# A change to a kernel

A Trainium2 kernel in raw Bass. Each change is traced through the code before it is run; then its result is given, and at the end why.

## The inputs

From the reference program:

~~~python
kernel_name = 'mk_adj_resnorm_d2_adj_r2_9dc927'
~~~

The reference program's inputs, by name, type and shape:

~~~text
x: float32 [4096, 128]
adj: float32 [4096, 4096]
L0_gnn_gat_W: float32 [3, 128, 128]
L0_gnn_gat_a: float32 [3, 256, 1]
L0_gnn_edge_Wih: float32 [384, 128]
L0_gnn_edge_Whh: float32 [384, 128]
L0_gnn_edge_bih: float32 [384]
L0_gnn_edge_bhh: float32 [384]
L0_gnn_node_Wih: float32 [384, 128]
L0_gnn_node_Whh: float32 [384, 128]
L0_gnn_node_bih: float32 [384]
L0_gnn_node_bhh: float32 [384]
L1_gnn_W: float32 [128, 128]
~~~

## The kernel

This version passes the check below. Parts that the changes do not touch are left out, as marked.

~~~python
from contextlib import ExitStack
import numpy as np
import concourse.bass as bass
from concourse import mybir
from concourse.alu_op_type import AluOpType as ALU
F32 = mybir.dt.float32
F32R = mybir.dt.float32r
BF16 = mybir.dt.bfloat16
I32 = mybir.dt.int32
ACT = mybir.ActivationFunctionType
AX_X = mybir.AxisListType.X
P = 128
N = 4096
H = 128
HEADS = 3
TILES = N // P
CHUNK = 512
CHUNKS = N // CHUNK
ROWS = CHUNK // P
GROUP = 4
GROUPS = TILES // GROUP
QUARTERS = 4
# ... lines 23 to 31 left out
    def sbuf(name, shape, dtype=F32):
        return stack.enter_context(nc.sbuf_tensor(name, shape, dtype))
    def psum(name, shape, dtype=F32):
        return stack.enter_context(nc.psum_tensor(name, shape, dtype))
    def semaphore(name):
        return stack.enter_context(nc.semaphore(name))
    return sbuf, psum, semaphore
def wait(engine, semaphore, count):
    if not isinstance(count, int) or count > 0:
        engine.wait_ge(semaphore, count)
# ... lines 42 to 45 left out
def score_phase(nc, io, dram, x_rows):
    with ExitStack() as stack:
        sbuf, psum, semaphore = memory(nc, stack)
        RING = 4
        x_high = sbuf("p0_x_high", [P, TILES, H], F32R)
        x_low = sbuf("p0_x_low", [P, TILES, H], F32R)
        x_cols = sbuf("p0_x_cols", [H, N])
# ... lines 53 to 62 left out
        low = sbuf("p0_low", [P, 2, ROWS, GROUP, P], F32R)
# ... lines 64 to 67 left out
        sums = sbuf("p0_sums", [P, 2, CHUNK])
# ... lines 69 to 109 left out
        def _(sync):
# ... lines 111 to 114 left out
            sync.dma_start(x_rows[:], io["x"].rearrange("(t p) h -> p t h", p=P)).then_inc(in_x_rows, 16)
            def load_chunk(c):
                for g in range(GROUPS):
                    slot = g % RING
                    wait(sync, parts_ready, GROUPS * c + g - RING + 1)
# ... lines 120 to 127 left out
            sync.dma_start(dram["flag"], flag[:]).then_inc(out_flag, 16)
            sync.wait_ge(out_flag, 16)
        @block.scalar
        def _(act):
            def load_diag(c, half):
                act.dma_start(diag[:, half], io["diag_row"][:, bass.ds(c * CHUNK, CHUNK)]
                              .broadcast_to([P, CHUNK])).then_inc(in_diag[half], 16)
            def raw_scores(c, half):
                act.wait_ge(scores_summed, c + 1)
                wait(act, scores_ready, c - 1)
                nc.scalar.copy(raw[:, half], ps_scores[0:SCORES, :]).then_inc(raw_ready, 1)
# ... lines 139 to 147 left out
            def chunk(c, half, former, last):
                for g in range(GROUPS):
                    slot, n = g % RING, GROUPS * c + g
                    act.wait_ge(in_adj[slot], 16 * (GROUPS // RING * c + g // RING + 1))
                    wait(act, group_done, n - RING + 1)
                    nc.scalar.copy(high[:, slot], adj_t[:, slot]).then_inc(high_ready, 1)
                    nc.scalar.activation(signs[:, slot], adj_t[:, slot], ACT.Sign).then_inc(signs_ready, 1)
                    if former and g == 5:
                        raw_scores(c - 1, 1 - half)
                    if former and g == 7:
                        store(c - 1, 1 - half, last)
# ... lines 159 to 161 left out
            nc.scalar.copy(wa[:], ps_setup[:, 0:SCORES]).then_inc(wa_ready, 1)
            act.wait_ge(in_x_rows, 16)
            for q in range(QUARTERS):
                part = slice(q * TILES // QUARTERS, (q + 1) * TILES // QUARTERS)
                nc.scalar.copy(x_high[:, part], x_rows[:, part]).then_inc(x_high_ready, 1)
# ... lines 167 to 177 left out
            for half in range(2):
                act.wait_ge(out_sums[half], 16 * CHUNKS // 2)
                act.wait_ge(out_scores[half], 16 * CHUNKS // 2)
        @block.vector
        def _(dve):
# ... lines 183 to 188 left out
            for at in (NEG_DIAG, POS_DIAG):
                nc.vector.tensor_copy(wa_placed[:, at:at + SCORES], wa[:]).then_inc(wa_ready, 1)
            for q in range(QUARTERS):
                part = slice(q * TILES // QUARTERS, (q + 1) * TILES // QUARTERS)
                dve.wait_ge(x_high_ready, q + 1)
                nc.vector.tensor_tensor(x_low[:, part], x_rows[:, part], x_high[:, part].bitcast(F32),
                                        ALU.subtract).then_inc(x_low_ready, 1)
# ... lines 196 to 199 left out
            source = u[:]
            for s in range(SPLITS):
# ... lines 202 to 204 left out
                if s < SPLITS - 1:
                    dve.wait_ge(u_step, 2 * s + 2)
                    nc.vector.tensor_tensor(rest[:, s], source, part, ALU.subtract).then_inc(u_step, 1)
                    dve.wait_ge(u_step, 2 * s + 3)
                    source = rest[:, s]
# ... lines 210 to 223 left out
            def neighbour_sums(c, half, i):
                nc.vector.tensor_tensor(diag_x[:], diag[:, half], x_cols[:, bass.ds(c * CHUNK, CHUNK)],
                                        ALU.mult).then_inc(diag_x_ready, 1)
# ... lines 227 to 235 left out
            def final_scores(c, half, i):
                dve.wait_ge(raw_ready, c + 1)
                wait(dve, out_scores[half], 16 * i)
                nc.vector.scalar_tensor_tensor(scores[:, half], raw[:, half], ALPHA, raw[:, half],
                                               ALU.mult, ALU.min).then_inc(scores_ready, 1)
            def chunk(c, half, i, former):
                d, d_half, d_i = c - 1, 1 - half, i if half else i - 1
                for g in range(GROUPS):
                    slot, n = g % RING, GROUPS * c + g
                    dve.wait_ge(high_ready, n + 1)
                    wait(dve, group_done, n - 1)
                    nc.vector.tensor_tensor(low[:, g % 2], adj_t[:, slot], high[:, slot].bitcast(F32),
                                            ALU.subtract)
                    dve.wait_ge(signs_ready, n + 1)
                    nc.vector.tensor_scalar(negative[:, g % 2], signs[:, slot], 0.0, None, ALU.is_lt) \
                      .then_inc(parts_ready, 1)
                    if former and g == 1:
                        diag_scores(d, d_half, d_i)
                    if former and g == 2:
                        mask_sums(d, d_half)
                    if former and g == 3:
                        neighbour_sums(d, d_half, d_i)
                    if former and g == 4:
                        count_negative(d, d_half)
                    if former and g == 6:
                        final_scores(d, d_half, d_i)
# ... lines 262 to 274 left out
            dve.wait_ge(most_ready, CHUNKS)
            nc.vector.tensor_reduce(flag[:], most[:], AX_X, ALU.max).then_inc(flag_ready, 1)
        @block.tensor
        def _(pe):
# ... lines 279 to 296 left out
            def chunk(c, half, former):
                wait(pe, sums_ready, c - 1)
                wait(pe, terms_ready, c - 1)
                nc.tensor.matmul(ps_diag[half][:], wa_placed[:], x_cols[:, bass.ds(c * CHUNK, CHUNK)],
                                 start=True, stop=True).then_inc(diag_summed, 1)
                for g in range(GROUPS):
                    slot = g % RING
                    pe.wait_ge(parts_ready, GROUPS * c + g + 1)
                    for k in range(GROUP):
                        t = g * GROUP + k
                        first, final = t == 0, t == TILES - 1
                        adj_high, adj_low = high[:, slot, :, k, :], low[:, g % 2, :, k, :]
                        nc.tensor.matmul(ps_sums[half][:], x_high[:, t, :], adj_high, start=first, stop=False)
                        nc.tensor.matmul(ps_sums[half][:], x_high[:, t, :], adj_low, start=False, stop=False)
                        nc.tensor.matmul(ps_sums[half][:], x_low[:, t, :], adj_high, start=False, stop=final)
                        nc.tensor.matmul(ps_masks[half][NEG:NEG + PARTS, :], u_parts[:, t, :],
                                         negative[:, g % 2, :, k, :], start=first, stop=final)
                        last = nc.tensor.matmul(ps_masks[half][SIGNED:SIGNED + PARTS, :], u_parts[:, t, :],
                                                signs[:, slot, :, k, :], start=first, stop=final)
                    last.then_inc(group_done, 1)
                    if former and g == 2:
                        score_sum(c - 1, 1 - half)
# ... lines 319 to 324 left out
def attention_phase(nc, io, dram, x_rows):
    with ExitStack() as stack:
        sbuf, psum, semaphore = memory(nc, stack)
        STAGES = QUARTERS
        RING = 4
# ... lines 330 to 340 left out
        support = sbuf("p1_support", [P, H])
        support_t = sbuf("p1_support_t", [H, 2, P])
        stage = sbuf("p1_stage", [P, STAGES, QUARTER])
        with ExitStack() as plain:
            place, _, _ = memory(nc, plain)
# ... lines 346 to 360 left out
        in_const = semaphore("p1_in_const")
# ... lines 362 to 369 left out
        in_adj = [semaphore(f"p1_in_adj{i}") for i in range(RING)]
# ... lines 371 to 376 left out
        att_ready = semaphore("p1_att_ready")
        turned = semaphore("p1_turned")
# ... lines 379 to 394 left out
        def _(sync):
            def load_any(t):
                wait(sync, weighted_ready, HEADS * GROUPS * t)
                sync.dma_start(any_rows[:], io["adj"][bass.ds(t * P, P), :]).then_inc(in_any_rows, 16)
# ... lines 399 to 410 left out
            def load_turned(t, g):
                slot = g % RING
                wait(sync, weighted_ready, GROUPS * t + g - RING + 1)
# ... lines 414 to 424 left out
            sync.dma_start(neg_e[:, 0, :], dram["scores"][0:1, :].broadcast_to([P, N])).then_inc(in_e[0], 16)
            sync.dma_start(flag[:], dram["flag"]).then_inc(in_flag, 16)
            sync.dma_start(identity[:], io["identity"]).then_inc(in_const, 16)
            sync.dma_start(w[:], io["w"]).then_inc(in_const, 16)
# ... lines 429 to 433 left out
            with sync.If(negative > 0):
# ... lines 435 to 438 left out
                sync.dma_start(any_off_diag[:], io["off_diagonal"]).then_inc(in_any_const, 16)
# ... lines 440 to 452 left out
        def _(pool):
            pool.wait_ge(in_const, 32)
            nc.gpsimd.tensor_scalar(big_diag[:], identity[:], BIG, None, ALU.mult).then_inc(big_diag_ready, 1)
            pool.wait_ge(big_diag_ready, 1)
            def mask_tile(t, slot):
                wait(pool, masked, QUARTERS * HEADS * (t - 1))
                for q in range(QUARTERS):
                    wait_apart(pool, in_stage[q], 16 * (t + 1), passed)
                    nc.gpsimd.tensor_scalar(absent[:, slot, q * QUARTER:(q + 1) * QUARTER], stage[:, q],
                                            0.0, BIG, ALU.is_le, ALU.mult).then_inc(quarter_masked, 1)
                pool.wait_ge(quarter_masked, QUARTERS * (t + 1))
                own = absent[:, slot, bass.ds(t * P, P)]
                nc.gpsimd.tensor_tensor(own, own, big_diag[:], ALU.add).then_inc(absent_ready, 1)
# ... lines 466 to 473 left out
            def pair(i, first, last):
                for slot in range(2):
                    t = 2 * i + slot
                    if not last:
                        mask_tile(t + 2, slot)
                    if not (first and slot == 0):
                        add_heads(t - 1)
# ... lines 481 to 496 left out
        def _(act):
            def sum_rows(t, q):
                act.wait_ge(in_stage[q], 16 * (t + 1))
                wait(act, rows_summed, QUARTERS * t + q)
                nc.scalar.activation(spare[:], stage[:, q], ACT.Copy,
                                     accum_out=row_parts[:, q, bass.ds(t, 1)]).then_inc(rows_summed, 1)
            def exponentiate(t, slot, h):
# ... lines 504 to 506 left out
                nc.scalar.activation(att[:, slot, h, :], att[:, slot, h, :], ACT.Exp,
                                     bias=least[:, slot, h, QUARTERS - 1:QUARTERS], scale=-1.0,
                                     accum_out=total[:, slot, h:h + 1]).then_inc(att_ready, 1)
            def exponentiate_any(t):
                for h in range(HEADS):
# ... lines 512 to 514 left out
                    nc.scalar.activation(any_att[:, 0], any_att[:, 0], ACT.Exp, bias=least[:, 0, h, 0:1],
                                         scale=-1.0, accum_out=total[:, 0, h:h + 1]).then_inc(att_ready, 1)
            def scale_heads(t, slot, parts=GROUPS):
# ... lines 518 to 523 left out
                for h in range(HEADS):
                    last = nc.scalar.activation(by_head[:, h], ps_support[:, h * P:(h + 1) * P], ACT.Copy,
                                                scale=inverse[:, slot, 1, h:h + 1])
# ... lines 527 to 535 left out
            def pair(i, first, last):
                for slot in range(2):
                    t = 2 * i + slot
                    before, attend = not (first and slot == 0), not (last and slot)
                    if before:
                        scale_heads(t - 1, 1 - slot)
                    for h in range(HEADS):
                        if attend:
                            exponentiate(t + 1, 1 - slot, h)
                        if h < HEADS - 1 and not last:
                            sum_rows(t + 2, 2 * h)
                            sum_rows(t + 2, 2 * h + 1)
                    if before:
                        store_support(t - 1, 1 - slot, i - 1 + slot)
            act.wait_ge(in_flag, 16)
            negative = act.value_load(flag[0:1, 0:1], min_val=0, max_val=N)
            with act.If(negative > 0):
# ... lines 553 to 559 left out
                act.dma_start(dram["row_parts"], row_parts[:]).then_inc(out_rows, 16)
                act.wait_ge(out_rows, 16)
                act.wait_ge(out_support[0], 16 * TILES)
            with act.Else():
# ... lines 564 to 576 left out
                act.dma_start(dram["row_parts"], row_parts[:]).then_inc(out_rows, 16)
# ... lines 578 to 581 left out
        def _(dve):
            def mask_scores(t, slot, k):
# ... lines 584 to 587 left out
                if h == 0:
                    wait_apart(dve, turned, GROUPS * (t - 2) + GROUPS // QUARTERS * (q + 1), passed)
# ... lines 590 to 592 left out
                nc.vector.tensor_tensor_reduce(
                    out=att[:, slot, h, cut], in0=absent[:, slot, cut], in1=neg_e[:, h, cut],
                    scale=1.0, scalar=least[:, slot, h, q - 1:q] if q else 3e38,
                    op0=ALU.add, op1=ALU.min, accum_out=least[:, slot, h, q:q + 1]).then_inc(masked, 1)
            def weigh(t, g):
                n = GROUPS * t + g
                slot = g % RING
                dve.wait_ge(turned, n + 1)
                dve.wait_ge(in_adj[slot], 16 * (GROUPS // RING * t + g // RING + 1))
# ... lines 602 to 606 left out
            def invert(t, slot, former=1):
                dve.wait_ge(att_ready, HEADS * (t + 1))
                wait(dve, by_head_ready, t - former)
# ... lines 610 to 614 left out
            def mask_any(t):
# ... lines 616 to 622 left out
                for h in range(HEADS):
                    dve.wait_ge(in_any_e, 32 * (HEADS * t + h + 1))
                    wait(dve, turned, GROUPS * (HEADS * t + h))
# ... lines 626 to 639 left out
                    for g in range(GROUPS):
                        m = GROUPS * (HEADS * t + h) + g
                        dve.wait_ge(turned, m + 1)
# ... lines 643 to 649 left out
            def pair(i, last):
                for slot in range(2):
                    t = 2 * i + slot
                    for g in range(GROUPS):
                        weigh(t, g)
                        if g == 0:
                            invert(t, slot)
                        for k in range(AHEAD + PER_TILE * g // GROUPS, AHEAD + PER_TILE * (g + 1) // GROUPS):
                            if k < PER_TILE and not (last and slot):
                                mask_scores(t + 1, 1 - slot, k)
                            elif k >= PER_TILE and not last:
                                mask_scores(t + 2, slot, k - PER_TILE)
# ... lines 662 to 670 left out
            with dve.Else():
                def mask_first(t):
                    for q in range(QUARTERS):
                        dve.wait_ge(in_stage[q], 16 * (t + 1))
                        nc.vector.tensor_scalar(absent[:, t, q * QUARTER:(q + 1) * QUARTER], stage[:, q],
                                                0.0, BIG, ALU.is_le, ALU.mult).then_inc(first_masked, 1)
# ... lines 677 to 679 left out
                    nc.vector.tensor_tensor(own, own, big_diag[:], ALU.add).then_inc(first_masked, 1)
# ... lines 681 to 694 left out
        def _(pe):
            pe.wait_ge(in_const, 32)
            def turn(t, slot, g):
                n = GROUPS * t + g
                if g == 0:
                    pe.wait_ge(att_ready, HEADS * (t + 1))
                wait(pe, weighted_ready, n - 1)
                for k in range(GROUP):
                    c = g * GROUP + k
                    for h in range(HEADS):
                        last = nc.tensor.transpose(ps_att[g % 2][:, k, h, :],
                                                   att[:, slot, h, c * P:(c + 1) * P], identity[:])
                last.then_inc(turned, 1)
# ... lines 708 to 728 left out
            def any_tile(t):
                for h in range(HEADS):
# ... lines 731 to 733 left out
                    for g in range(GROUPS):
# ... lines 735 to 740 left out
                        last.then_inc(turned, 1)
# ... lines 742 to 750 left out
            def pair(i, first, last):
                for slot in range(2):
                    t = 2 * i + slot
                    for g in range(GROUPS):
                        if g < GROUPS - 1:
                            turn(t, slot, g + 1)
                        elif not (last and slot):
                            turn(t + 1, 1 - slot, 0)
                        gather(t, g)
                        if not (first and slot == 0):
                            if g == 0:
                                project(t - 1)
                            if g == 5:
                                turn_support(t - 1)
            pe.wait_ge(in_flag, 16)
            negative = pe.value_load(flag[0:1, 0:1], min_val=0, max_val=N)
            with pe.If(negative > 0):
                any_tile(0)
                with pe.Fori(1, TILES) as t:
                    any_tile(t)
            with pe.Else():
                turn(0, 0, 0)
                pair(0, True, False)
                with pe.Fori(1, TILES // 2 - 1) as i:
                    pair(i, False, False)
                pair(TILES // 2 - 1, False, True)
                project(TILES - 1)
                turn_support(TILES - 1)
def update_phase(nc, io, dram, x_rows, out):
    with ExitStack() as stack:
# ... lines 781 to 788 stand in the diff
        bias_half = sbuf("p2_bias_half", [H, CELLS, GATES])
        bias_state_half = sbuf("p2_bias_state_half", [H, CELLS, GATES])
        identity = sbuf("p2_identity", [P, P])
        diag = sbuf("p2_diag", [P, TILES])
        mixed = sbuf("p2_mixed", [P, TILES, H])
        stats = sbuf("p2_stats", [P, TILES, nc.vector.BN_STATS_DIM])
        moments = sbuf("p2_moments", [P, TILES, 2])
        row_parts = sbuf("p2_row_parts", [P, QUARTERS, TILES])
        row_sum = sbuf("p2_row_sum", [P, 3, TILES])
        roots = sbuf("p2_roots", [P, 2, TILES])
        inverse = sbuf("p2_inverse", [P, 2, TILES])
        variance = sbuf("p2_variance", [P, TILES])
        RING = 4
        scaled_high = sbuf("p3_scaled_high", [P, TILES, H], F32R)
        scaled_low = sbuf("p3_scaled_low", [P, TILES, H], F32R)
# ... lines 804 to 825 stand in the diff
        second_stats = sbuf("p3_stats", [P, ROWS, nc.vector.BN_STATS_DIM])
        second_moments = sbuf("p3_moments", [P, ROWS, 2])
        second_variance = sbuf("p3_variance", [P, ROWS])
        root = sbuf("p3_root", [P, ROWS])
        second_inverse = sbuf("p3_inverse", [P, ROWS])
        result = sbuf("p3_result", [P, 2, ROWS, H])
        gates = [[psum(f"p2_gate{c}{g}", [P, CHUNK]) for g in range(4)] for c in range(CELLS)]
        turned = gates[1][0]
# ... lines 834 to 840 stand in the diff
        act_gates = semaphore("p2_act_gates")
        gated_ready = semaphore("p2_gated_ready")
        pre_ready = semaphore("p2_pre_ready")
        new_ready = semaphore("p2_new_ready")
        change_ready = semaphore("p2_change_ready")
        scaled_ready = semaphore("p2_scaled_ready")
        cell_ready = semaphore("p2_cell_ready")
        both_ready = semaphore("p2_both_ready")
        both_turned = semaphore("p2_both_turned")
        mixed_ready = semaphore("p2_mixed_ready")
# ... lines 851 to 856 left out
        scaled_high_ready = semaphore("p3_scaled_high_ready")
        scaled_low_ready = semaphore("p3_scaled_low_ready")
        in_w1 = semaphore("p3_in_w1")
        in_adj = [semaphore(f"p3_in_adj{i}") for i in range(RING)]
# ... lines 861 to 871 left out
        variance_ready = semaphore("p3_variance_ready")
        root_ready = semaphore("p3_root_ready")
        second_inverse_ready = semaphore("p3_inverse_ready")
        result_ready = semaphore("p3_result_ready")
        out_done = [semaphore(f"p3_out_done{i}") for i in range(2)]
        passed = semaphore("p2_passed")
        block = stack.enter_context(nc.Block())
# ... lines 879 to 904 stand in the diff
                sync.dma_start(out[bass.ds(c * CHUNK, CHUNK), :].rearrange("(j p) h -> p j h", p=P),
                               result[:, half]).then_inc(out_done[half], 16)
            def load_chunk(c, half, stores):
                for g in range(GROUPS):
                    slot = g % RING
                    wait(sync, low_ready, GROUPS * c + g - RING + 1)
                    sync.dma_start(
                        adj_t[:, slot],
                        io["adj_t"][bass.ds(c * ROWS, ROWS), :, g * GROUP:(g + 1) * GROUP, :]
# ... lines 914 to 918 left out
            with sync.Fori(1, CHUNKS // 2) as i:
                load_chunk(2 * i, 0, True)
                load_chunk(2 * i + 1, 1, True)
            store(CHUNKS - 2, 0)
            store(CHUNKS - 1, 1)
            for half in range(2):
# ... lines 925 to 951 stand in the diff
                nc.gpsimd.tensor_tensor(own[:], scaled_high[:, at, :].bitcast(F32),
                                        scaled_low[:, at, :].bitcast(F32), ALU.add).then_inc(own_ready, 1)
            pool.wait_ge(scaled_low_ready, TILES)
            own_rows(0)
            with pool.Fori(1, CHUNKS) as c:
# ... lines 957 to 983 stand in the diff
            def scale_rows(g):
                for t in range(g * GROUP, (g + 1) * GROUP):
                    act.wait_ge(normed, t + 1)
                    nc.scalar.activation(scaled_high[:, t], mixed[:, t], ACT.Copy,
                                         scale=inverse[:, 1, t:t + 1]).then_inc(scaled_high_ready, 1)
            def gather_end(c, half):
                act.wait_ge(chunk_done, c + 1)
                wait(act, out_summed, c)
                nc.scalar.copy(gathered[:], ps_gathered[half][:]).then_inc(gathered_ready, 1)
            def positive(c, half):
                act.wait_ge(out_summed, c + 1)
                wait(act, second_ready, c)
                for j in range(ROWS):
                    last = nc.scalar.activation(relu[:, j], ps_out[half][:, j], ACT.Relu,
                                                scale=inverse[:, 1, bass.ds(c * ROWS + j, 1)])
# ... lines 999 to 1002 left out
            def chunk(c, half, former):
                d, d_half = c - 1, 1 - half
                for g in range(GROUPS):
                    slot, n = g % RING, GROUPS * c + g
                    if not former:
                        scale_rows(g)
                    act.wait_ge(in_adj[slot], 16 * (GROUPS // RING * c + g // RING + 1))
                    wait(act, group_done, n - RING + 1)
                    nc.scalar.copy(high[:, slot], adj_t[:, slot]).then_inc(high_ready, 1)
                    if former and g == 1:
                        gather_end(d, d_half)
                    if former and g == 4:
                        positive(d, d_half)
                    if former and g == 7:
                        second_root(d)
            act.wait_ge(inverse_ready, 1)
            chunk(0, 0, False)
            chunk(1, 1, True)
            with act.Fori(1, CHUNKS // 2) as i:
                chunk(2 * i, 0, True)
                chunk(2 * i + 1, 1, True)
            gather_end(CHUNKS - 1, 1)
            positive(CHUNKS - 1, 1)
            second_root(CHUNKS - 1)
        @block.vector
        def _(dve):
            dve.wait_ge(in_const, 16 * 11)
            nc.vector.tensor_tensor(bias_sum[:], bias_in[:], bias_state[:], ALU.add).then_inc(bias_step, 1)
# ... lines 1031 to 1052 stand in the diff
                    last = nc.vector.scalar_tensor_tensor(
                        mixed[:, bass.ds(c * ROWS + j, 1), :].rearrange("p j h -> p (j h)"),
                        turned[:, j * P:(j + 1) * P], diag[:, bass.ds(c * ROWS + j, 1)],
                        x_rows[:, bass.ds(c * ROWS + j, 1), :].rearrange("p j h -> p (j h)"),
                        ALU.mult, ALU.add)
                last.then_inc(mixed_ready, 1)
            def row_stats(c):
                wait_apart(dve, mixed_ready, c + 1, passed)
                for j in range(ROWS):
                    last = nc.vector.bn_stats(
# ... lines 1063 to 1083 stand in the diff
            last.then_inc(moments_ready, 1)
            dve.wait_ge(moments_ready, 1)
            nc.vector.tensor_scalar(variance[:], moments[:, :, 1], EPS, None, ALU.add).then_inc(end_step, 1)
            for k in range(2):
                nc.vector.tensor_tensor(row_sum[:, k], row_parts[:, 2 * k], row_parts[:, 2 * k + 1], ALU.add) \
                  .then_inc(end_step, 1)
            dve.wait_ge(end_step, 3)
            nc.vector.tensor_tensor(row_sum[:, 0], row_sum[:, 0], row_sum[:, 1], ALU.add).then_inc(end_step, 1)
            dve.wait_ge(end_step, 4)
            nc.vector.tensor_scalar(row_sum[:, 2], row_sum[:, 0], 1.0, None, ALU.add).then_inc(end_step, 1)
# ... lines 1094 to 1096 left out
            def rows_of(g):
                return range(g * GROUP, (g + 1) * GROUP)
            def norm_rows(g):
                for t in rows_of(g):
                    nc.vector.tensor_scalar(mixed[:, t], mixed[:, t], moments[:, t, 0:1],
                                            inverse[:, 0, t:t + 1], ALU.subtract, ALU.mult).then_inc(normed, 1)
            def scaled_rest(g):
                for t in rows_of(g):
                    dve.wait_ge(scaled_high_ready, t + 1)
                    nc.vector.scalar_tensor_tensor(scaled_low[:, t], mixed[:, t], inverse[:, 1, t:t + 1],
                                                   scaled_high[:, t].bitcast(F32), ALU.mult, ALU.subtract) \
# ... lines 1108 to 1135 left out
            def second_chunk(c, half, i, former):
                d, d_half, d_i = c - 1, 1 - half, i if half else i - 1
                for g in range(GROUPS):
# ... lines 1139 to 1144 left out
                    wait(dve, group_done, n - RING + 1)
                    nc.vector.tensor_tensor(low[:, slot], adj_t[:, slot], high[:, slot].bitcast(F32),
                                            ALU.subtract).then_inc(low_ready, 1)
                    if former and g == 5:
                        second_mix(d)
                    if former and g == 7:
# ... lines 1151 to 1156 left out
            with dve.Fori(2, CHUNKS // 2) as i:
                second_chunk(2 * i, 0, i, True)
                second_chunk(2 * i + 1, 1, i, True)
            second_mix(CHUNKS - 1)
            second_norm(CHUNKS - 1, 1, CHUNKS // 2 - 1)
        @block.tensor
        def _(pe):
            pe.wait_ge(in_const, 16 * 11)
# ... lines 1165 to 1205 stand in the diff
                for j in range(ROWS):
                    last = nc.tensor.matmul(ps_out[half][:, j], gathered[:, j * P:(j + 1) * P], w1[:],
                                            start=True, stop=True)
                last.then_inc(out_summed, 1)
            def second_chunk(c, half, former):
                wait(pe, gathered_ready, c - 1)
                for g in range(GROUPS):
                    if not former:
                        pe.wait_ge(scaled_low_ready, GROUP * (g + 1))
                    pe.wait_ge(low_ready, GROUPS * c + g + 1)
                    for k in range(GROUP):
                        t = g * GROUP + k
                        adj_high, adj_low = high[:, g % RING, :, k, :], low[:, g % RING, :, k, :]
# ... lines 1219 to 1223 left out
                    if former and g == 1:
                        rows_out(c - 1, 1 - half)
                pe.wait_ge(own_ready, c + 1)
                for j in range(ROWS):
# ... lines 1228 to 1237 left out
def two_layers(nc, io, out):
    dram = {
        "scores": nc.dram_tensor("neg_scores", [SCORES, N], F32).ap(),
        "sums": nc.dram_tensor("neighbour_sums", [H, N], F32).ap(),
        "support": nc.dram_tensor("edge_support", [H, N], F32).ap(),
        "row_parts": nc.dram_tensor("row_parts", [P, QUARTERS, TILES], F32).ap(),
        "flag": nc.dram_tensor("negative_flag", [1, 1], I32).ap(),
# ... lines 1245 to 1261 left out
def kernel(x, adj, L0_gnn_gat_W, L0_gnn_gat_a, L0_gnn_edge_Wih, L0_gnn_edge_Whh, L0_gnn_edge_bih,
# ... lines 1263 to 1297 left out
    io = {name: nc.dram_tensor(f"in_{name}", a.shape, mybir.dt.from_np(a.dtype), kind="ExternalInput").ap()
# ... lines 1299 to 1303 left out
~~~

## The check

Each version is built for the chip and then run in the instruction-level simulator with its race detector on. The run must end, and the outputs must be finite and agree with the reference within bounds. A version can fail by a data race, a semaphore race, a deadlock, NaN or inf, wrong values, a read of memory that it has not written, or a refusal by the build. The simulator fills memory that was never written with NaN and refuses most reads of bytes that still belong to an earlier tile.

## Change 1, to the kernel above

~~~diff
--- before.py
+++ after.py
@@ -781,8 +781,13 @@
         sbuf, psum, semaphore = memory(nc, stack)
         GATES = 3
         CELLS = 2
-        w_in = sbuf("p2_w_in", [H, CELLS, GATES, H])
-        w_state = sbuf("p2_w_state", [H, CELLS, GATES, H])
+        EDGE, NODE = 0, 1
+        STATE = 2
+        INPUTS = 3
+        IN, OF_STATE = 0, 1
+        w = sbuf("p2_w", [H, CELLS, 2, GATES, H])
+        w_high = sbuf("p2_w_high", [H, CELLS, 2, GATES, H], F32R)
+        w_low = sbuf("p2_w_low", [H, CELLS, 2, GATES, H], F32R)
         bias_in = sbuf("p2_bias_in", [H, CELLS, GATES])
         bias_state = sbuf("p2_bias_state", [H, CELLS, GATES])
         bias_sum = sbuf("p2_bias_sum", [H, CELLS, GATES])
@@ -804,22 +809,24 @@
         own = sbuf("p3_own", [P, ROWS, H])
         w1 = sbuf("p3_w1", [H, H])
         adj_t = sbuf("p3_adj_t", [P, RING, ROWS, GROUP, P])
-        low = sbuf("p3_low", [P, RING, ROWS, GROUP, P], F32R)
         with ExitStack() as cells:
             place, _, _ = memory(nc, cells)
-            support = place("p2_support", [H, 2, CELLS, CHUNK])
+            inputs = place("p2_inputs", [H, 2, INPUTS, CHUNK])
+            inputs_high = place("p2_inputs_high", [H, 2, INPUTS, CHUNK], F32R)
+            inputs_low = place("p2_inputs_low", [H, 2, INPUTS, CHUNK], F32R)
             state = place("p2_state", [H, 2, CHUNK])
-            reset = place("p2_reset", [H, CHUNK])
-            update = place("p2_update", [H, CHUNK])
-            half_state = place("p2_half_state", [H, CHUNK])
-            gated = place("p2_gated", [H, CHUNK])
-            pre = place("p2_pre", [H, CHUNK])
-            new = place("p2_new", [H, CHUNK])
-            change = place("p2_change", [H, CHUNK])
-            scaled = place("p2_scaled", [H, CHUNK])
+            reset = place("p2_reset", [H, CELLS, CHUNK])
+            update = place("p2_update", [H, CELLS, CHUNK])
+            half_state = place("p2_half_state", [H, CELLS, CHUNK])
+            gated = place("p2_gated", [H, CELLS, CHUNK])
+            pre = place("p2_pre", [H, CELLS, CHUNK])
+            new = place("p2_new", [H, CELLS, CHUNK])
+            change = place("p2_change", [H, CELLS, CHUNK])
+            scaled = place("p2_scaled", [H, CELLS, CHUNK])
             cell_out = place("p2_cell_out", [H, CELLS, CHUNK])
-            both = place("p2_both", [H, CHUNK])
+            both = place("p2_both", [H, 2, CHUNK])
         high = sbuf("p3_high", [P, RING, ROWS, GROUP, P], F32R)
+        low = sbuf("p3_low", [P, RING, ROWS, GROUP, P], F32R)
         gathered = sbuf("p3_gathered", [H, CHUNK])
         relu = sbuf("p3_relu", [P, ROWS, H])
         second = sbuf("p3_second", [P, ROWS, H])
@@ -834,7 +841,12 @@
         ps_gathered = gates[0][0:2]
         ps_out = [bank[:].rearrange("p (j h) -> p j h", j=ROWS) for bank in gates[0][2:4]]
         in_const = semaphore("p2_in_const")
+        w_high_ready = semaphore("p2_w_high_ready")
+        w_low_ready = semaphore("p2_w_low_ready")
+        inputs_high_ready = semaphore("p2_inputs_high_ready")
+        inputs_low_ready = semaphore("p2_inputs_low_ready")
         in_chunk = [semaphore(f"p2_in_chunk{i}") for i in range(2)]
+        in_state = [semaphore(f"p2_in_state{i}") for i in range(2)]
         bias_step = semaphore("p2_bias_step")
         bias_ready = semaphore("p2_bias_ready")
         gates_summed = semaphore("p2_gates_summed")
@@ -879,26 +891,36 @@
         @block.sync
         def _(sync):
             for c, cell in enumerate(("edge", "node")):
-                sync.dma_start(w_in[:, c], io[f"{cell}_w_in"]).then_inc(in_const, 16)
-                sync.dma_start(w_state[:, c], io[f"{cell}_w_state"]).then_inc(in_const, 16)
+                sync.dma_start(w[:, c, IN], io[f"{cell}_w_in"]).then_inc(in_const, 16)
+                sync.dma_start(w[:, c, OF_STATE], io[f"{cell}_w_state"]).then_inc(in_const, 16)
                 sync.dma_start(bias_in[:, c], io[f"{cell}_bias_in"]).then_inc(in_const, 16)
                 sync.dma_start(bias_state[:, c], io[f"{cell}_bias_state"]).then_inc(in_const, 16)
             sync.dma_start(identity[:], io["identity"]).then_inc(in_const, 16)
             sync.dma_start(diag[:], io["diag_cols"]).then_inc(in_const, 16)
             sync.dma_start(row_parts[:], dram["row_parts"]).then_inc(in_const, 16)
-            def pair(i):
-                for half in range(2):
-                    c = 2 * i + half
-                    wait(sync, cell_ready, 2 * (c - 1))
-                    wait(sync, gates_summed, 2 * (c - 1))
-                    wait(sync, change_ready, 2 * (c - 1))
-                    at = bass.ds(c * CHUNK, CHUNK)
-                    sync.dma_start(support[:, half, 0], dram["sums"][:, at]).then_inc(in_chunk[half], 16)
-                    sync.dma_start(support[:, half, 1], dram["support"][:, at]).then_inc(in_chunk[half], 16)
-                    sync.dma_start(state[:, half], io["x_cols"][:, at]).then_inc(in_chunk[half], 16)
-            pair(0)
-            with sync.Fori(1, CHUNKS // 2) as i:
-                pair(i)
+            def load_inputs(c, half):
+                wait(sync, inputs_low_ready, c - 1)
+                at = bass.ds(c * CHUNK, CHUNK)
+                sync.dma_start(inputs[:, half, EDGE], dram["sums"][:, at]).then_inc(in_chunk[half], 16)
+                sync.dma_start(inputs[:, half, NODE], dram["support"][:, at]).then_inc(in_chunk[half], 16)
+                sync.dma_start(inputs[:, half, STATE], io["x_cols"][:, at]).then_inc(in_chunk[half], 16)
+            def load_state(c, half):
+                wait(sync, change_ready, CELLS * (c - 1))
+                sync.dma_start(state[:, half], io["x_cols"][:, bass.ds(c * CHUNK, CHUNK)]) \
+                    .then_inc(in_state[half], 16)
+            load_inputs(0, 0)
+            load_inputs(1, 1)
+            load_state(0, 0)
+            load_inputs(2, 0)
+            load_state(1, 1)
+            with sync.Fori(1, CHUNKS // 2 - 1) as i:
+                load_inputs(2 * i + 1, 1)
+                load_state(2 * i, 0)
+                load_inputs(2 * i + 2, 0)
+                load_state(2 * i + 1, 1)
+            load_inputs(CHUNKS - 1, 1)
+            load_state(CHUNKS - 2, 0)
+            load_state(CHUNKS - 1, 1)
             sync.dma_start(w1[:], io["w1_t"]).then_inc(in_w1, 16)
             def store(c, half):
                 sync.wait_ge(result_ready, c + 1)
@@ -925,27 +947,29 @@
                 sync.wait_ge(out_done[half], 16 * CHUNKS // 2)
         @block.gpsimd
         def _(pool):
-            def cell(n, half):
+            def state_change(n, k, half):
                 pool.wait_ge(new_ready, n + 1)
-                wait(pool, scaled_ready, n)
-                nc.gpsimd.tensor_tensor(change[:], state[:, half], new[:], ALU.subtract) \
+                wait(pool, scaled_ready, n - 1)
+                nc.gpsimd.tensor_tensor(change[:, k], state[:, half], new[:, k], ALU.subtract) \
                   .then_inc(change_ready, 1)
-            def pair(i):
-                for half in range(2):
-                    for k in range(CELLS):
-                        cell(CELLS * (2 * i + half) + k, half)
-                    c = 2 * i + half
-                    pool.wait_ge(cell_ready, CELLS * (c + 1))
-                    wait(pool, both_turned, c)
-                    nc.gpsimd.tensor_tensor(both[:], cell_out[:, 0], cell_out[:, 1], ALU.add) \
-                      .then_inc(both_ready, 1)
-            pool.wait_ge(in_chunk[0], 48)
-            pool.wait_ge(in_chunk[1], 48)
-            pair(0)
+            def add_cells(c, half):
+                pool.wait_ge(cell_ready, CELLS * (c + 1))
+                wait(pool, both_turned, c - 1)
+                nc.gpsimd.tensor_tensor(both[:, half], cell_out[:, EDGE], cell_out[:, NODE], ALU.add) \
+                  .then_inc(both_ready, 1)
+            def chunk(c, half, i, former):
+                if former:
+                    state_change(CELLS * c - 1, NODE, 1 - half)
+                    add_cells(c - 1, 1 - half)
+                pool.wait_ge(in_state[half], 16 * (i + 1))
+                state_change(CELLS * c, EDGE, half)
+            chunk(0, 0, 0, False)
+            chunk(1, 1, 0, True)
             with pool.Fori(1, CHUNKS // 2) as i:
-                for half in range(2):
-                    pool.wait_ge(in_chunk[half], 48 * (i + 1))
-                pair(i)
+                chunk(2 * i, 0, i, True)
+                chunk(2 * i + 1, 1, i, True)
+            state_change(CELLS * CHUNKS - 1, NODE, 1)
+            add_cells(CHUNKS - 1, 1)
             def own_rows(c):
                 wait(pool, chunk_done, c)
                 at = bass.ds(c * ROWS, ROWS)
@@ -957,27 +981,46 @@
                 own_rows(c)
         @block.scalar
         def _(act):
-            act.wait_ge(bias_ready, 1)
-            def cell(n, k):
+            act.wait_ge(in_const, 16 * 11)
+            nc.scalar.copy(w_high[:], w[:]).then_inc(w_high_ready, 1)
+            def high_inputs(c, half, i):
+                act.wait_ge(in_chunk[half], 48 * (i + 1))
+                wait(act, gates_summed, CELLS * (c - 1))
+                nc.scalar.copy(inputs_high[:, half], inputs[:, half]).then_inc(inputs_high_ready, 1)
+            def gate_values(n, k):
                 ps = gates[k]
                 act.wait_ge(gates_summed, n + 1)
-                wait(act, gated_ready, n)
-                wait(act, scaled_ready, n)
-                nc.scalar.activation(reset[:], ps[0][:], ACT.Tanh, bias=bias_half[:, k, 0:1], scale=0.5)
-                nc.scalar.activation(half_state[:], ps[3][:], ACT.Identity,
+                wait(act, scaled_ready, n - 1)
+                nc.scalar.activation(reset[:, k], ps[0][:], ACT.Tanh, bias=bias_half[:, k, 0:1], scale=0.5)
+                nc.scalar.activation(half_state[:, k], ps[3][:], ACT.Identity,
                                      bias=bias_state_half[:, k, 2:3], scale=0.5)
-                nc.scalar.activation(update[:], ps[1][:], ACT.Tanh, bias=bias_half[:, k, 1:2], scale=0.5) \
+                nc.scalar.activation(update[:, k], ps[1][:], ACT.Tanh, bias=bias_half[:, k, 1:2], scale=0.5) \
                   .then_inc(act_gates, 1)
+            def new_state(n, k):
                 act.wait_ge(pre_ready, n + 1)
-                wait(act, change_ready, n)
-                wait(act, cell_ready, n)
-                nc.scalar.activation(new[:], pre[:], ACT.Tanh, bias=bias_in[:, k, 2:3]) \
+                wait(act, change_ready, n - 1)
+                wait(act, cell_ready, n - 1)
+                nc.scalar.activation(new[:, k], pre[:, k], ACT.Tanh, bias=bias_in[:, k, 2:3]) \
                   .then_inc(new_ready, 1)
-            for k in range(CELLS):
-                cell(k, k)
-            with act.Fori(1, CHUNKS) as c:
-                for k in range(CELLS):
-                    cell(CELLS * c + k, k)
+            def cells(c, half, i, former, last):
+                n = CELLS * c
+                gate_values(n, EDGE)
+                if former:
+                    new_state(n - 1, NODE)
+                if not last:
+                    high_inputs(c + 1, 1 - half, i + half)
+                gate_values(n + 1, NODE)
+                new_state(n, EDGE)
+            high_inputs(0, 0, 0)
+            act.wait_ge(bias_ready, 1)
+            cells(0, 0, 0, False, False)
+            cells(1, 1, 0, True, False)
+            with act.Fori(1, CHUNKS // 2 - 1) as i:
+                cells(2 * i, 0, i, True, False)
+                cells(2 * i + 1, 1, i, True, False)
+            cells(CHUNKS - 2, 0, CHUNKS // 2 - 1, True, False)
+            cells(CHUNKS - 1, 1, CHUNKS // 2 - 1, True, True)
+            new_state(CELLS * CHUNKS - 1, NODE)
             act.wait_ge(end_step, 5)
             nc.scalar.activation(roots[:, 0], variance[:], ACT.Sqrt)
             nc.scalar.activation(roots[:, 1], row_sum[:, 2], ACT.Sqrt).then_inc(roots_ready, 1)
@@ -1031,22 +1074,29 @@
             nc.vector.tensor_scalar(bias_state_half[:], bias_state[:], 0.5, None, ALU.mult)
             dve.wait_ge(bias_step, 1)
             nc.vector.tensor_scalar(bias_half[:], bias_sum[:], 0.5, None, ALU.mult).then_inc(bias_ready, 1)
+            dve.wait_ge(w_high_ready, 1)
+            nc.vector.tensor_tensor(w_low[:], w[:], w_high[:].bitcast(F32), ALU.subtract) \
+              .then_inc(w_low_ready, 1)
+            def low_inputs(c, half):
+                dve.wait_ge(inputs_high_ready, c + 1)
+                nc.vector.tensor_tensor(inputs_low[:, half], inputs[:, half],
+                                        inputs_high[:, half].bitcast(F32), ALU.subtract) \
+                  .then_inc(inputs_low_ready, 1)
             def gate(n, k):
-                ps = gates[k]
                 dve.wait_ge(act_gates, n + 1)
-                nc.vector.scalar_tensor_tensor(gated[:], reset[:], 1.0, half_state[:], ALU.add, ALU.mult) \
-                  .then_inc(gated_ready, 1)
+                nc.vector.scalar_tensor_tensor(gated[:, k], reset[:, k], 1.0, half_state[:, k],
+                                               ALU.add, ALU.mult).then_inc(gated_ready, 1)
                 dve.wait_ge(gated_ready, n + 1)
-                wait(dve, new_ready, n)
-                nc.vector.tensor_tensor(pre[:], ps[2][:], gated[:], ALU.add).then_inc(pre_ready, 1)
+                wait(dve, new_ready, n - 1)
+                nc.vector.tensor_tensor(pre[:, k], gates[k][2][:], gated[:, k], ALU.add).then_inc(pre_ready, 1)
             def blend(c, n, k):
                 dve.wait_ge(change_ready, n + 1)
-                nc.vector.scalar_tensor_tensor(scaled[:], update[:], 1.0, change[:], ALU.add, ALU.mult) \
-                  .then_inc(scaled_ready, 1)
+                nc.vector.scalar_tensor_tensor(scaled[:, k], update[:, k], 1.0, change[:, k],
+                                               ALU.add, ALU.mult).then_inc(scaled_ready, 1)
                 dve.wait_ge(scaled_ready, n + 1)
                 wait(dve, both_ready, c)
-                nc.vector.scalar_tensor_tensor(cell_out[:, k], scaled[:], 0.5, new[:], ALU.mult, ALU.add) \
-                  .then_inc(cell_ready, 1)
+                nc.vector.scalar_tensor_tensor(cell_out[:, k], scaled[:, k], 0.5, new[:, k],
+                                               ALU.mult, ALU.add).then_inc(cell_ready, 1)
             def mix(c):
                 dve.wait_ge(both_turned, c + 1)
                 for j in range(ROWS):
@@ -1063,21 +1113,31 @@
                         stats[:, bass.ds(c * ROWS + j, 1), :].rearrange("p j s -> p (j s)"),
                         mixed[:, bass.ds(c * ROWS + j, 1), :].rearrange("p j h -> p (j h)"))
                 last.then_inc(stats_ready, 1)
-            def chunk(c, former):
+            def cells(c, half, former, mixes, last):
                 n = CELLS * c
-                gate(n, 0)
+                gate(n, EDGE)
+                if mixes:
+                    mix(c - 2)
                 if former:
-                    mix(c - 1)
-                blend(c, n, 0)
-                if former:
-                    row_stats(c - 1)
-                gate(n + 1, 1)
-                blend(c, n + 1, 1)
-            chunk(0, False)
-            with dve.Fori(1, CHUNKS) as c:
-                chunk(c, True)
-            mix(CHUNKS - 1)
-            row_stats(CHUNKS - 1)
+                    blend(c - 1, n - 1, NODE)
+                if not last:
+                    low_inputs(c + 1, 1 - half)
+                if mixes:
+                    row_stats(c - 2)
+                gate(n + 1, NODE)
+                blend(c, n, EDGE)
+            low_inputs(0, 0)
+            cells(0, 0, False, False, False)
+            cells(1, 1, True, False, False)
+            with dve.Fori(1, CHUNKS // 2 - 1) as i:
+                cells(2 * i, 0, True, True, False)
+                cells(2 * i + 1, 1, True, True, False)
+            cells(CHUNKS - 2, 0, True, True, False)
+            cells(CHUNKS - 1, 1, True, True, True)
+            blend(CHUNKS - 1, CELLS * CHUNKS - 1, NODE)
+            for c in (CHUNKS - 2, CHUNKS - 1):
+                mix(c)
+                row_stats(c)
             dve.wait_ge(stats_ready, CHUNKS)
             for t in range(TILES):
                 last = nc.vector.bn_aggr(moments[:, t], stats[:, t])
@@ -1165,41 +1225,51 @@
             def banks_free(n):
                 wait(pe, pre_ready, n - 1)
                 wait(pe, act_gates, n - 1)
-            def gate_sum(k, g, s, x):
-                ps = gates[k]
-                nc.tensor.matmul(ps[g][:], w_in[:, k, g], s, start=True, stop=False)
-                return nc.tensor.matmul(ps[g][:], w_state[:, k, g], x, start=False, stop=True)
-            def new_sums(k, s, x):
-                nc.tensor.matmul(gates[k][2][:], w_in[:, k, 2], s, start=True, stop=True)
-                return nc.tensor.matmul(gates[k][3][:], w_state[:, k, 2], x, start=True, stop=True)
-            def turn(c):
+            def product(ps, weights, source, start, stop):
+                k, of, g = weights
+                half, kind = source
+                high_w, low_w = w_high[:, k, of, g], w_low[:, k, of, g]
+                high_s, low_s = inputs_high[:, half, kind], inputs_low[:, half, kind]
+                nc.tensor.matmul(ps, high_w, high_s, start=start, stop=False)
+                nc.tensor.matmul(ps, high_w, low_s, start=False, stop=False)
+                return nc.tensor.matmul(ps, low_w, high_s, start=False, stop=stop)
+            def gate_sum(k, g, half):
+                product(gates[k][g][:], (k, IN, g), (half, k), True, False)
+                return product(gates[k][g][:], (k, OF_STATE, g), (half, STATE), False, True)
+            def new_sums(k, half):
+                product(gates[k][2][:], (k, IN, 2), (half, k), True, True)
+                return product(gates[k][3][:], (k, OF_STATE, 2), (half, STATE), True, True)
+            def turn(c, half):
                 pe.wait_ge(both_ready, c + 1)
                 for j in range(ROWS):
-                    last = nc.tensor.transpose(turned[:, j * P:(j + 1) * P], both[:, j * P:(j + 1) * P],
+                    last = nc.tensor.transpose(turned[:, j * P:(j + 1) * P], both[:, half, j * P:(j + 1) * P],
                                                identity[:])
                 last.then_inc(both_turned, 1)
-            def chunk(c, half, i, former):
-                pe.wait_ge(in_chunk[half], 48 * (i + 1))
-                x = state[:, half]
+            def chunk(c, half, turns):
+                pe.wait_ge(inputs_low_ready, c + 1)
                 n = CELLS * c
                 banks_free(n)
-                gate_sum(0, 0, support[:, half, 0], x)
-                gate_sum(0, 1, support[:, half, 0], x)
-                new_sums(0, support[:, half, 0], x).then_inc(gates_summed, 1)
+                gate_sum(EDGE, 0, half)
+                gate_sum(EDGE, 1, half)
+                new_sums(EDGE, half).then_inc(gates_summed, 1)
                 banks_free(n + 1)
-                gate_sum(1, 1, support[:, half, 1], x)
-                new_sums(1, support[:, half, 1], x)
-                if former:
-                    turn(c - 1)
-                    pe.wait_ge(mixed_ready, c)
-                gate_sum(1, 0, support[:, half, 1], x).then_inc(gates_summed, 1)
-            chunk(0, 0, 0, False)
-            chunk(1, 1, 0, True)
+                if turns:
+                    turn(c - 2, half)
+                gate_sum(NODE, 1, half)
+                new_sums(NODE, half)
+                if turns:
+                    pe.wait_ge(mixed_ready, c - 1)
+                gate_sum(NODE, 0, half).then_inc(gates_summed, 1)
+            pe.wait_ge(w_low_ready, 1)
+            chunk(0, 0, False)
+            chunk(1, 1, False)
             with pe.Fori(1, CHUNKS // 2) as i:
-                chunk(2 * i, 0, i, True)
-                chunk(2 * i + 1, 1, i, True)
+                chunk(2 * i, 0, True)
+                chunk(2 * i + 1, 1, True)
             pe.wait_ge(act_gates, CELLS * CHUNKS)
-            turn(CHUNKS - 1)
+            turn(CHUNKS - 2, 0)
+            pe.wait_ge(mixed_ready, CHUNKS - 1)
+            turn(CHUNKS - 1, 1)
             def rows_out(c, half):
                 pe.wait_ge(gathered_ready, c + 1)
                 wait(pe, relu_ready, c - 1)
~~~

### Trace

1. The diff in order.
 - Constants EDGE, NODE, STATE, IN, OF_STATE; `w`, `w_high`, `w_low` replace `w_in` and `w_state`.
 - `low` moves below the `cells` stack. `inputs*` replace `support`, and eight work buffers gain a CELLS axis. `both` gains a half axis.
 - New semaphores: `w_high_ready`, `w_low_ready`, `inputs_high_ready`, `inputs_low_ready`, `in_state[2]`.
 - Sync: `load_inputs` and `load_state`, reordered.
 - Pool: `state_change` and `add_cells`, skewed by one chunk.
 - ACT: `high_inputs`, `gate_values`, `new_state`.
 - DVE: `low_inputs`, skewed `blend`, `mix` two chunks late.
 - PE: three-term F32R `product`, `turn(c - 2, half)`.

2. Space, in bytes per partition. x_rows 16384, three w buffers 18432, five biases 120, identity 512, diag 128, mixed 16384, stats about 768, moments 256, row_parts 512, row_sum 384, roots and inverse 512, variance 128, scaled pair 32768, own 2048, w1 512, adj_t 32768: 122616. The cells block is inputs 3 x 12288, state 4096, eight at 4096, cell_out 4096, both 4096: 81920. The peak is 204536. The Trainium skill's SBUF page gives about 208 KiB usable (212992), leaving about 8.4 KB. The later overlay (high and low 65536, then gathered, relu, second, result and small ones) is smaller than the cells block.

3. Overlay. Does `high` or `low` overwrite live cell data? ACT enters its phase-3 `chunk(0, 0, False)` after `act.wait_ge(inverse_ready, 1)`. The DVE passes `stats_ready` CHUNKS first, which needs mix 7, turn 7, add 7 and all sixteen blends. Those imply every change, tanh and gate sum. `low` is written by the DVE after that same chain. `adj_t`, the DMA target that sync may fill early, stays outside the overlay.

4. Constants. There are 4 x 2 + 3 = 11 loads, and ACT now waits `16 * 11` before `copy(w_high[:], w[:])`. The DVE subtracts after `w_high_ready` 1, and the PE starts after `w_low_ready` 1, which covers both halves. Matmul operands are all F32R, written by ACT or DVE as F32R, as with x_high. `w[:]` has four free dims [2,2,3,128], while the skill's scalar-operand page calls the two-tensor layout three 3-D patterns. The tile is dense, so its dims merge to a single run. The printed lines do not show the builder merging them; this is left as residual risk.

5. Input slots. `load_inputs(c)` waits `inputs_low_ready` c - 1, so low_inputs(c - 2) has read the slot, and with it the ACT copy that preceded it. `high_inputs(c)` waits `gates_summed` 2(c - 1), so PE chunk c - 2 is done with inputs_high. `low_inputs(c)` follows through `inputs_high_ready`, so inputs_low is free too. Counts: cells(1,1,0) calls high_inputs(2,0,1) and waits 96, the second set on half 0; c = 7 takes half 1, i = 3, 192. The next increments of a slot come only after ACT passed its wait, so no foreign increment can meet it.

6. State. `load_state(c)` waits `change_ready` 2(c - 1): both changes of c - 2 are done. Pool waits `in_state[half]` 16(i + 1) before EDGE of c; NODE of c is later on Pool and no reload precedes it, since load c + 2 needs `change_ready` 2c + 2.

7. Slots by k, cell n against n - 2. reset, update, half_state: `scaled_ready` n - 1 means blend n - 2 read update, which followed gated and pre n - 2. gated is also covered through `act_gates` n + 1. pre: `new_ready` n - 1. new: `change_ready` and `cell_ready` n - 1. change: `scaled_ready` n - 1. scaled: change n needs new n, which needed `cell_ready` n - 1. cell_out: `both_ready` c means add c - 1 is done before chunk c writes. both: `both_turned` c - 1 frees the half used by c - 2. On the DVE itself, gated to pre and scaled to cell_out keep their own waits, which the skill requires since DRAIN does not make a read-after-write safe.

8. PSUM. Each gate bank is 512 fp32, eight banks in all. `banks_free(n)` waits pre and act_gates n - 1, so cell n - 2 has been read. `turned` is gates[1][0]: turn(c - 2) comes after banks_free(n + 1), with the bank read by ACT for the previous NODE; `gate_sum(NODE, 0)` waits `mixed_ready` c - 1, hence mix(c - 2) has read it. At the end: act_gates 16, turn 6, mixed_ready 7, turn 7. Flags: gate_sum runs start, four accumulates, stop; each new_sums product opens and closes its own bank. No two open groups share a bank.

9. Deadlock, first trips. ACT: h0, g0, h1, g1, n0, then g2, n1, h2, g3, n2, then g4, n3, h3, g5, n4. DVE: l0, gate0, l1, gate1, b0, then gate2, b1, l2, gate3, b2, then gate4, mix0, b3, l3, stats0, gate5, b4.
 - g2 needs gates_summed 3 (PE needs pre 1) and scaled 1 (b0). n1 needs pre 2. b1 needs change 2, hence n1.
 - g3 needs scaled 2, which is b1, ahead of gate3. Pool adds chunk 0 at cell_ready 2 and then changes cell 2, so b2's both_ready 1 is met.

10. The tight loop is chunk 2: sum 5 waits mix0, mix0 follows gate4, gate4 needs g4, and g4 needs gates_summed 5, raised before the turn. g4 needs scaled 3, which is b2, already done. turn 0 needs both_ready 1 from Pool's earlier add. No cycle. g5 then needs scaled 4, b3, which precedes gate5; b3 needs n3, which precedes h3.

11. Sync order: in0, in1, st0, in2, st1, then in3 (low 2), st2 (change 2), in4 (low 3), st3 (change 4). h4 in cells 3 needs in4, behind st2 only. The loop i = 1, 2 ends at in6, st5; then in7 (low 6), st6 (change 10), st7 (change 12). low 6 is low_inputs(5), in DVE cells 4, so it does not depend on in7.

12. Last trips. DVE cells(7) mixes 5, skips low_inputs, then blend 15, mix 6, stats 6, mix 7, stats 7. Pool ends with change 15 and add 7, needing cell_ready 16 from blend 15, which precedes mix 6. PE's turn 7 needs both_ready 8 and mixed 7. ACT's last new_state(15) needs pre 16, from gate 15 in cells 7. All counts meet. `row_stats` still uses `wait_apart`, whose body is left out.

13. Values. Three products drop only the low-by-low term, the split already used for neighbour sums. Gate indices pair IN with k and OF_STATE with STATE. The tanh-half algebra is unchanged.

14. Weighing: no race, cycle or stale read was found. The riskiest moved access is the turn into gates[1][0] ahead of the NODE sums, closed by `pe.wait_ge(mixed_ready, c - 1)`. What remains is the four-dim whole-tile operand. The forecast is that the version should pass.

Verdict before the run: it passes the check (chance of passing: 84 in 100).

### Result

The version passed the check.

## Why change 1 passed

A near version deadlocked:

~~~text
DeadlockException: Deadlock detected!
simulate(): machine quiescent with 9 timeline(s) still parked — deadlock:
  Core 0: ACT waits for SP, SP waits for PL, PL waits for ACT.
  The program has branches, so an instruction said to be still to come may never run.
  Core 0: ACT is stuck at I-5469 (EventSemaphore, just before kernel.py:974): p2_in_chunk0 (Sem181) is 48 and must be >= 96. SP I-5147 (DMACopy, kernel.py:904) would add 16, but comes 1 instruction after I-7673, where SP is stuck; 2 more instructions would add to it.
[cut]
~~~

From that version to this one (the hunks that bear on the fault; 2 others are left out):

~~~diff
--- before.py
+++ after.py
@@ -815,4 +815,5 @@
             inputs_high = place("p2_inputs_high", [H, 2, INPUTS, CHUNK], F32R)
             inputs_low = place("p2_inputs_low", [H, 2, INPUTS, CHUNK], F32R)
+            state = place("p2_state", [H, 2, CHUNK])
             reset = place("p2_reset", [H, CELLS, CHUNK])
             update = place("p2_update", [H, CELLS, CHUNK])
@@ -846,4 +847,5 @@
         inputs_low_ready = semaphore("p2_inputs_low_ready")
         in_chunk = [semaphore(f"p2_in_chunk{i}") for i in range(2)]
+        in_state = [semaphore(f"p2_in_state{i}") for i in range(2)]
         bias_step = semaphore("p2_bias_step")
         bias_ready = semaphore("p2_bias_ready")
@@ -897,15 +899,27 @@
             sync.dma_start(diag[:], io["diag_cols"]).then_inc(in_const, 16)
             sync.dma_start(row_parts[:], dram["row_parts"]).then_inc(in_const, 16)
-            def pair(i):
-                for half in range(2):
-                    c = 2 * i + half
-                    wait(sync, change_ready, CELLS * (c - 1))
-                    at = bass.ds(c * CHUNK, CHUNK)
-                    sync.dma_start(inputs[:, half, EDGE], dram["sums"][:, at]).then_inc(in_chunk[half], 16)
-                    sync.dma_start(inputs[:, half, NODE], dram["support"][:, at]).then_inc(in_chunk[half], 16)
-                    sync.dma_start(inputs[:, half, STATE], io["x_cols"][:, at]).then_inc(in_chunk[half], 16)
-            pair(0)
-            with sync.Fori(1, CHUNKS // 2) as i:
-                pair(i)
+            def load_inputs(c, half):
+                wait(sync, inputs_low_ready, c - 1)
+                at = bass.ds(c * CHUNK, CHUNK)
+                sync.dma_start(inputs[:, half, EDGE], dram["sums"][:, at]).then_inc(in_chunk[half], 16)
+                sync.dma_start(inputs[:, half, NODE], dram["support"][:, at]).then_inc(in_chunk[half], 16)
+                sync.dma_start(inputs[:, half, STATE], io["x_cols"][:, at]).then_inc(in_chunk[half], 16)
+            def load_state(c, half):
+                wait(sync, change_ready, CELLS * (c - 1))
+                sync.dma_start(state[:, half], io["x_cols"][:, bass.ds(c * CHUNK, CHUNK)]) \
+                    .then_inc(in_state[half], 16)
+            load_inputs(0, 0)
+            load_inputs(1, 1)
+            load_state(0, 0)
+            load_inputs(2, 0)
+            load_state(1, 1)
+            with sync.Fori(1, CHUNKS // 2 - 1) as i:
+                load_inputs(2 * i + 1, 1)
+                load_state(2 * i, 0)
+                load_inputs(2 * i + 2, 0)
+                load_state(2 * i + 1, 1)
+            load_inputs(CHUNKS - 1, 1)
+            load_state(CHUNKS - 2, 0)
+            load_state(CHUNKS - 1, 1)
             sync.dma_start(w1[:], io["w1_t"]).then_inc(in_w1, 16)
             def store(c, half):
@@ -937,5 +951,5 @@
                 pool.wait_ge(new_ready, n + 1)
                 wait(pool, scaled_ready, n - 1)
-                nc.gpsimd.tensor_tensor(change[:, k], inputs[:, half, STATE], new[:, k], ALU.subtract) \
+                nc.gpsimd.tensor_tensor(change[:, k], state[:, half], new[:, k], ALU.subtract) \
                   .then_inc(change_ready, 1)
             def add_cells(c, half):
@@ -944,14 +958,15 @@
                 nc.gpsimd.tensor_tensor(both[:, half], cell_out[:, EDGE], cell_out[:, NODE], ALU.add) \
                   .then_inc(both_ready, 1)
-            def chunk(c, half, former):
+            def chunk(c, half, i, former):
                 if former:
                     state_change(CELLS * c - 1, NODE, 1 - half)
                     add_cells(c - 1, 1 - half)
+                pool.wait_ge(in_state[half], 16 * (i + 1))
                 state_change(CELLS * c, EDGE, half)
-            chunk(0, 0, False)
-            chunk(1, 1, True)
+            chunk(0, 0, 0, False)
+            chunk(1, 1, 0, True)
             with pool.Fori(1, CHUNKS // 2) as i:
-                chunk(2 * i, 0, True)
-                chunk(2 * i + 1, 1, True)
+                chunk(2 * i, 0, i, True)
+                chunk(2 * i + 1, 1, i, True)
             state_change(CELLS * CHUNKS - 1, NODE, 1)
             add_cells(CHUNKS - 1, 1)
@@ -989,10 +1004,10 @@
                   .then_inc(new_ready, 1)
             def cells(c, half, i, former, last):
-                if not last:
-                    high_inputs(c + 1, 1 - half, i + half)
                 n = CELLS * c
                 gate_values(n, EDGE)
                 if former:
                     new_state(n - 1, NODE)
+                if not last:
+                    high_inputs(c + 1, 1 - half, i + half)
                 gate_values(n + 1, NODE)
                 new_state(n, EDGE)
~~~

The likeliest break was a prefetch cycle: ACT needs chunk c + 1's inputs before it has finished chunk c - 1's NODE cell. `load_inputs` waits `wait(sync, inputs_low_ready, c - 1)`, so the reload of half 0 for chunk 2 needs only `low_inputs(0)`. That call and the ACT copy before it depend on no later state.

The near version waited `change_ready, CELLS * (c - 1)` before the same three loads, because Pool still read `inputs[:, half, STATE]`. Chunk 2 then needed `change_ready` 2, the change of cell 1, which needs `new_state(1, NODE)`. ACT issued `high_inputs(2, ...)` at the head of `cells(1, ...)`, ahead of that `new_state`. The message shows this: `p2_in_chunk0` is 48 and must be 96, and SP is stuck at I-7673, likely the `change_ready` wait, with Pool likely at `new_ready`.

The separate `state` buffer lets `load_state` carry the `change_ready` wait, and `load_inputs(2, 0)` is queued before any `load_state` with a positive count. ACT also moves its prefetch later, behind `new_state(n - 1, NODE)`; whether either change alone would suffice is not run. The rule, from code and message: an in-order engine cannot wait for something that its own later instruction enables.

On a chip. No chip run of this version is shown, and a pass in the simulator leaves that open.

The trace in hindsight. The forecast was right. Steps 9 to 11 decided it: they put n1 before h2 on ACT and in2 before st1 on sync, with st2 the first state load that waits (`change_ready` 2), so in4, beside low 3, waits on the state changes only as far as n1, which ACT issues two chunks before h4. Recounted: 204536 bytes at peak, `in_chunk` 48, 96 and 192, `change_ready` 10 and 12 for st6 and st7. The result settles step 4's doubt about the dense whole-tile `w` operand as far as the build and simulator go. Step 12 left `wait_apart` unread, its body being left out, and step 3 leans on `inverse_ready`, whose increment is left out, though the printed `end_step` chain also orders it.

To carry over. When a prefetch is added to a rotating buffer, check that the wait guarding its reload does not depend on an instruction queued later on the engine that waits for the prefetched data. A late reader on another engine may need its own copy and semaphore.
